# A change to a kernel

A Trainium2 kernel in Tile. Each change is traced through the code before it is run; then its result is given, and at the end why.

## The inputs

The reference program's inputs, by name, type and shape:

~~~text
x: float32 [64, 64, 256]
ctx_1024: float32 [64, 256, 256]
mask_BxS2_bf0: bool [64, 256]
L0_xattn_Wq: float32 [256, 256]
L0_xattn_bq: float32 [256]
L0_xattn_Wk: float32 [256, 256]
L0_xattn_bk: float32 [256]
L0_xattn_Wv: float32 [256, 256]
L0_xattn_bv: float32 [256]
L0_xattn_Wo: float32 [256, 256]
L0_xattn_bo: float32 [256]
L0_attn_Wq: float32 [256, 128]
L0_attn_Wk: float32 [256, 128]
L0_attn_Wg1: float32 [256, 16]
L0_attn_Wg2: float32 [16, 128]
L0_attn_Wv: float32 [256, 256]
L0_attn_Wg: float32 [256, 256]
L0_attn_bg: float32 [256]
L0_attn_Wo: float32 [256, 256]
L0_ffn_shared_gate: float32 [256, 704]
L0_ffn_shared_up: float32 [256, 704]
L0_ffn_shared_down: float32 [704, 256]
L0_ffn_routed_gate: float32 [7, 256, 704]
L0_ffn_routed_up: float32 [7, 256, 704]
L0_ffn_routed_down: float32 [7, 704, 256]
L0_ffn_Wr: float32 [256, 7]
L0_ffn_routing_bias: float32 [7]
~~~

## The kernel

This version passes the check below. Parts that the changes do not touch are left out, as marked.

~~~python
from contextlib import ExitStack
import numpy as np
import concourse.bass as bass
import concourse.tile as tile
from concourse import mybir
from concourse._compat import with_exitstack
F32 = mybir.dt.float32
U8 = mybir.dt.uint8
U32 = mybir.dt.uint32
I32 = mybir.dt.int32
F32R = mybir.dt.float32r
BF16 = mybir.dt.bfloat16
AF = mybir.ActivationFunctionType
ALU = mybir.AluOpType
PSUM = bass.MemoryType.PSUM
DRAM = bass.MemoryType.DRAM
P = 128
D = 256
NB = 64
SQ = 64
SK = 256
H = 16
TB = 512
TQ = 256
NT = 2
HID = 704
TT = 256
NTT = TT // P
NTILE = (2 * NB * SQ + 7 * (TT - 1)) // TT
NL, TL = 2, 2 * P
NU = NB * SQ // TL
SHARED_FIRST = 12
WK = 2 * HID
WCOLS = 2 * WK + 6 * D
WCUT = (0, WK, 2 * WK, WCOLS)
EPS = 1e-5
NEG = -(2.0 ** 127)
_CONST = [
    ("ident", P), ("rope", 3 * SK), ("causal", SK), ("causT", SQ), ("parity", 2), ("iota", 8), ("mean", P), ("head", H),
    ("ltri", P), ("tile_no", 64), ("slot_no", P + 1), ("token", NB * SQ // P),
]
_AT, _W = {}, 0
# ... lines 43 to 45 left out
def _constants():
    p = np.arange(P)
    c = {}
    c["ident"] = np.eye(P)
    inv = (np.float32(1.0) / np.float32(10000.0) ** (np.arange(0, 16, 2, dtype=np.float32) / np.float32(16))).astype(np.float32)
    t = (np.arange(SK, dtype=np.float32)[None, :] * inv[:, None]).astype(np.float32)
    cos, sin = np.cos(t)[(p // 8) % 8], np.sin(t)[(p // 8) % 8]
    c["rope"] = np.concatenate([-sin, cos, sin], 1)
    i = (p % SQ)[:, None]
    j = np.arange(SK)[None, :]
    c["causal"] = np.where(j - i >= SK - SQ + 1, NEG, 0.0)
    c["parity"] = ((p // 8) % 2)[:, None] == np.arange(2)[None, :]
    c["causT"] = c["causal"][0:SQ, P:].T
    c["iota"] = np.broadcast_to(np.arange(8)[None, :], (P, 8))
    c["mean"] = ((p // 8)[:, None] == (p // 8)[None, :]) / 16.0
    c["head"] = ((p // 8)[:, None] == np.arange(H)[None, :]) / 16.0
    c["ltri"] = p[:, None] < p[None, :]
    c["tile_no"] = np.broadcast_to(TT * np.arange(64)[None, :], (P, 64))
    c["slot_no"] = np.concatenate([np.broadcast_to(p[None, :], (P, P)), p[:, None]], 1)
    c["token"] = p[:, None] + P * np.arange(NB * SQ // P)[None, :] - NB * SQ
    main = np.concatenate([np.asarray(c[n], np.float32).reshape(P, w) for n, w in _CONST], 1)
    return np.ascontiguousarray(main)
@with_exitstack
def perceiver_layer(ctx: ExitStack, tc: tile.TileContext, a: dict, out: bass.AP):
    nc = tc.nc
    x = a["x"]
    keep = ctx.enter_context(tc.tile_pool(name="keep", bufs=1))
    def const(pool, name):
        lo, hi = _AT[name]
        t = pool.tile([P, hi - lo], F32, tag=f"c_{name}", name=f"c_{name}")
        nc.sync.dma_start(t, a["const"][:, lo:hi])
        return t
    def rows(pool, name, k=2):
        src = a[name]
        t = pool.tile([P, k, src.shape[1]], F32, tag=f"w_{name}", name=f"w_{name}")
        nc.sync.dma_start(t, src.rearrange("(k p) n -> p k n", p=P))
        return t
    def column(pool, name):
        t = pool.tile([P, 2], F32, tag=f"v_{name}", name=f"v_{name}")
        nc.sync.dma_start(t, a[name])
        return t
    def spread(pool, name):
        n = a[name].shape[0]
        t = pool.tile([P, n], F32, tag=f"s_{name}", name=f"s_{name}")
        nc.sync.dma_start(t, a[name].unsqueeze(0).to_broadcast([P, n]))
        return t
    ident = const(keep, "ident")
    eps = keep.tile([P, 1], F32, tag="eps", name="eps")
    nc.vector.memset(eps, EPS)
    dr = ctx.enter_context(tc.tile_pool(name="dram", bufs=1, space=DRAM))
    xn_d = dr.tile([NB * SQ + P, D], F32, tag="xn_d", name="xn_d")
    xs_d = dr.tile([NB * SQ, D], F32, tag="xs_d", name="xs_d")
    tiles = lambda t, lo, n: t[lo * P : (lo + n) * P, :].rearrange("(t p) d -> p t d", p=P)
    NG = NB * SQ // P
    logit = keep.tile([P, 7, NG], F32, tag="logit", name="logit")
    def split(hi, lo, src, eng):
        nc.scalar.copy(hi, src)
        eng.tensor_sub(lo, src, hi.bitcast(F32))
    half = keep.tile([P, NT], F32, tag="half", name="half")
    nc.vector.memset(half, -0.5)
    def layernorm(xb, xn, sb, nt=NT):
        st = sb.tile([P, NT, 6], F32, tag="ln_st", name="ln_st", bufs=2)
        mv = sb.tile([P, NT, 2], F32, tag="ln_mv", name="ln_mv", bufs=2)
        rs = sb.tile([P, NT], F32, tag="ln_rs", name="ln_rs", bufs=2)
        for t in range(nt):
            nc.vector.bn_stats(st[:, t, :], xb[:, t, :])
            nc.vector.bn_aggr(mv[:, t, :], st[:, t, :])
        nc.vector.tensor_scalar_add(rs[:, 0:nt], mv[:, 0:nt, 1], EPS)
        nc.gpsimd.tensor_tensor(rs[:, 0:nt], rs[:, 0:nt], half[:, 0:nt], ALU.pow)
        for t in range(nt):
            nc.vector.tensor_scalar(
                xn[:, t, :], xb[:, t, :], mv[:, t, 0:1], rs[:, t : t + 1], ALU.subtract, ALU.mult
            )
    la = ctx.enter_context(ExitStack())
    lw = la.enter_context(tc.tile_pool(name="law", bufs=1))
    ls = la.enter_context(tc.tile_pool(name="la", bufs=1))
    lp = la.enter_context(tc.tile_pool(name="lap", bufs=1, space=PSUM))
    ld = la.enter_context(tc.tile_pool(name="ladram", bufs=2, space=DRAM))
    def parts(shape, tag, pool, bufs=1):
        return tuple(
            pool.tile(shape, F32R, tag=f"{tag}_{s}", name=f"{tag}_{s}", bufs=bufs) for s in "hl"
        )
    def weight(name, pool, stage):
        n = a[name].shape[1]
        w = parts([P, 2, n], f"w_{name}", pool)
        t = stage[0].tile([P, 2, D], F32, tag=stage[1], name="w_st", bufs=stage[2])
        nc.sync.dma_start(t[:, :, 0:n], a[name].rearrange("(k p) n -> p k n", p=P))
        split(w[0], w[1], t[:, :, 0:n], nc.vector)
        return w
    def project(pt, w, cols, xT):
        i = 0
        for k in range(2):
            for u, v in ((0, 0), (1, 0), (0, 1)):
                nc.tensor.matmul(pt, w[u][:, k, cols], xT[v][:, k, :], start=(i == 0), stop=(i == 5))
                i += 1
    def project_rows(pt, xT, cols, w):
        i = 0
        for k in range(2):
            for u, v in ((0, 0), (0, 1), (1, 0)):
                nc.tensor.matmul(pt, xT[u][:, k, cols], w[v][:, k, :], start=(i == 0), stop=(i == 5))
                i += 1
    running, now = [], 0
    def spawn(steps, lag=0):
        running.append([now, steps, lag])
    def run_due():
        for r in list(running):
            while r[0] <= now:
                tc.cur_priority += r[2]
                wait = next(r[1], None)
                tc.cur_priority -= r[2]
                if wait is None:
                    running.remove(r)
                    break
                r[0] += wait
    class turns:
        pools, n = [], 0
        @classmethod
        def tile(cls, shape, dt, name):
            cls.n += 1
            pool, tag, bufs = cls.pools[cls.n % len(cls.pools)]
            return pool.tile(shape, dt, tag=tag, name=name, bufs=bufs)
    PM = 1
    LAG, LBANKS = 0, 2
    pace = [PM]
    VB, SB_, CY, CM = 4, 2, 1, 1
    QMUL, OADD = (1, 3, 5, 7), ()
    wl = {}
    done = [0]
    def linear_attention(u):
        one = lambda tag, bufs, shape=(P, TL): ls.tile(list(shape), F32, tag=tag, name=tag, bufs=bufs)
        two = lambda t: t.unsqueeze(1).to_broadcast([P, 2, TL])
        lps = lambda shape: turns.tile(shape, F32, name="l_ps")
        def turned(xn):
            pt = lps([P, 2, TL])
            for k in range(2):
                for t in range(NL):
                    nc.tensor.transpose(
                        pt[:, k, t * P : (t + 1) * P], xn[:, t, k * P : (k + 1) * P], ident
                    )
            return pt
        xn = one("xr", 2, (P, NL, D))
        nc.sync.dma_start(xn, tiles(xs_d, u * NL, NL))
        yield 2
        layernorm(xn, xn, ls, NL)
        yield 2
        xT = parts([P, 2, TL], "xT", ls, 2)
        split(xT[0], xT[1], turned(xn), nc.vector)
        yield 1
        st = one("l_st", 1, (P, 3, TL))
        k, q, g = (st[:, i, :] for i in range(3))
        sd = ld.tile([P, 3 * TL], F32, tag="sd", name="sd")
        pt = lps([P, 2, TL])
        project(pt[:, 0, :], wl["Wk"], slice(0, P), xT)
        project(pt[:, 1, :], wl["g12"], slice(0, P), xT)
        nc.scalar.mul(k, pt[:, 0, :], 8 ** -0.5)
        lt = one("l_t", 1)
        nc.scalar.activation(lt, pt[:, 1, :], AF.Abs)
        nc.vector.tensor_scalar_min(g, pt[:, 1, :], 0.0)
        nc.scalar.activation(lt, lt, AF.Exp, scale=-1.0)
        nc.scalar.activation(lt, lt, AF.Ln, bias=1.0)
        nc.vector.tensor_sub(g, g, lt)
        nc.scalar.activation(g, g, AF.Exp, scale=1.0 / 16.0)
        nc.vector.memset(g.rearrange("p (b s) -> p b s", s=SQ)[:, :, 0:1], 0.0)
        yield 1
        pt = lps([P, TL])
        project(pt, wl["Wq"], slice(0, P), xT)
        nc.scalar.copy(q, pt)
        nc.sync.dma_start(sd, st.rearrange("p i t -> p (i t)"))
        yield 1
        def load(d):
            t = one("l_vb", VB, (P, 3, TL))
            src = sd.rearrange("(h d) t -> h d t", d=8)[:, d, :]
            nc.sync.dma_start(
                t.rearrange("p i t -> p (i t)"), src.unsqueeze(1).to_broadcast([H, 8, 3 * TL])
            )
            return t
        loaded = {i: load(i) for i in range(VB - 1)}
        v = one("l_v", 2, (P, 2, TL))
        pt = lps([P, 2, TL])
        for c in range(2):
            project(pt[:, c, :], wl["Wv"], slice(c * P, (c + 1) * P), xT)
        nc.scalar.copy(v, pt)
        yield 1
        gate = one("l_gate", 2, (P, 2, TL))
        o = one("l_o", 2, (P, 2, TL))
        for d in range(8):
            if d + VB - 1 < 8:
                loaded[d + VB - 1] = load(d + VB - 1)
            t = loaded.pop(d)
            k, q, g = (t[:, i, :] for i in range(3))
            s = one("l_s", SB_, (P, 2, TL))
            nc.vector.tensor_mul(s, v, two(k))
            for c in range(2):
                nc.vector.tensor_tensor_scan(s[:, c, :], g, s[:, c, :], 0.0, ALU.mult, ALU.add)
            if d == 0:
                nc.gpsimd.tensor_mul(o, s, two(q))
            else:
                (nc.vector if d in QMUL else nc.gpsimd).tensor_mul(s, s, two(q))
                (nc.vector if d in OADD else nc.gpsimd).tensor_add(o, o, s)
            if d == 0:
                pt = lps([P, 2, TL])
                for c in range(2):
                    project(pt[:, c, :], wl["Wg"], slice(c * P, (c + 1) * P), xT)
                nc.vector.tensor_tensor(
                    gate, pt, wl["bg"].unsqueeze(2).to_broadcast([P, 2, TL]), ALU.add
                )
            if d == 2:
                nc.scalar.activation(gate, gate, AF.Silu)
            if d % 2 == 1:
                yield 1 + CY
        yield CM
        pt = lps([P, TL])
        for c in range(2):
            nc.tensor.matmul(pt, wl["mean"], o[:, c, :], start=(c == 0), stop=(c == 1))
        nc.vector.tensor_tensor(o, o, two(pt), ALU.subtract)
        sq = one("l_x", 1, (P, 2, TL))
        nc.scalar.activation(sq, o, AF.Square)
        nc.gpsimd.tensor_mul(o, o, gate)
        yield 1
        vt = lps([P, NL, H])
        for t in range(NL):
            for c in range(2):
                nc.tensor.matmul(
                    vt[:, t, :], sq[:, c, t * P : (t + 1) * P], wl["head"], start=(c == 0), stop=(c == 1)
                )
        y, z, w = (one(t, 1, (P, NL, H)) for t in ("n_y", "n_z", "n_w"))
        nc.vector.tensor_scalar_add(z, vt, EPS)
        nc.scalar.activation(y, z, AF.Ln)
        nc.scalar.activation(y, y, AF.Exp, scale=-0.5)
        nc.vector.tensor_mul(w, y, y)
        nc.vector.tensor_mul(w, w, z)
        nc.vector.tensor_scalar(w, w, -0.5, 1.5, ALU.mult, ALU.add)
        nc.vector.tensor_mul(y, y, w)
        ye = one("l_t", 1, (P, NL, P))
        nc.vector.tensor_copy(
            ye.rearrange("p t (h e) -> p t h e", e=8), y.unsqueeze(3).to_broadcast([P, NL, H, 8])
        )
        yield 1
        pt = lps([P, TL])
        for t in range(NL):
            nc.tensor.transpose(pt[:, t * P : (t + 1) * P], ye[:, t, :], ident)
        nc.vector.tensor_tensor(o, o, two(pt), ALU.mult)
        oT = parts([P, 2, TL], "xT", ls, 2)
        split(oT[0], oT[1], o, nc.gpsimd)
        xb = one("xb", 1, (P, NL, D))
        nc.sync.dma_start(xb, tiles(xs_d, u * NL, NL))
        yield 1
        pt = lps([P, NL, D])
        for t in range(NL):
            project_rows(pt[:, t, :], oT, slice(t * P, (t + 1) * P), wl["Wo"])
        nc.vector.tensor_tensor(xb, xb, pt, ALU.add)
        nc.sync.dma_start(tiles(xs_d, u * NL, NL), xb)
        yield 1
        layernorm(xb, xb, ls, NL)
        nc.sync.dma_start(tiles(xn_d, u * NL, NL), xb)
        yield 1
        xT = one("l_x", 1, (P, 2, TL))
        nc.scalar.copy(xT, turned(xb))
        yield 1
        pt = lps([P, NL, 8])
        for t in range(NL):
            for k in range(2):
                nc.tensor.matmul(
                    pt[:, t, 0:7], xT[:, k, t * P : (t + 1) * P], wl["r"][:, k, :],
                    start=(k == 0), stop=(k == 1),
                )
        nc.vector.tensor_tensor(
            logit[:, :, u * NL : (u + 1) * NL].rearrange("p e g -> p g e"), pt[:, :, 0:7],
            wl["rb"].unsqueeze(1).to_broadcast([P, NL, 7]), ALU.mult,
        )
    def load_linear_attention():
        for n in ("Wq", "Wk", "Wv", "Wg", "Wo"):
            wl[n] = weight(f"at_{n}", lw, (ls, "l_o", 2))
        wl["bg"] = column(lw, "at_bg")
        wl["mean"], wl["head"] = const(lw, "mean"), const(lw, "head")
        wl["r"], wl["rb"] = rows(lw, "ff_Wr"), spread(lw, "ff_rb")
        w = wl["g12"] = parts([P, 2, P], "w_g12", lw)
        g1 = ls.tile([16, D], F32, tag="l_o", name="g1", bufs=2)
        g2 = ls.tile([16, P], F32, tag="l_o", name="g2", bufs=2)
        nc.sync.dma_start(g1, a["at_Wg1T"])
        nc.sync.dma_start(g2, a["at_Wg2"])
        pt = turns.tile([P, 2, P], F32, name="g12_ps")
        for k in range(2):
            nc.tensor.matmul(pt[:, k, :], g1[:, k * P : (k + 1) * P], g2, start=True, stop=True)
        split(w[0], w[1], pt, nc.vector)
    units = [0, 0, 0]
    def linear_attention_unit(u):
        for n in linear_attention(u):
            yield n * pace[0]
        units[1] += 1
    def more_linear_attention(ready, pace):
        if units[0] < min(ready, NU) and now >= units[2]:
            spawn(linear_attention_unit(units[0]), LAG)
            units[0] += 1
            units[2] = now + pace
    with ExitStack() as mix:
        cw = mix.enter_context(tc.tile_pool(name="mixw", bufs=1, side="right"))
        sb = mix.enter_context(tc.tile_pool(name="mix", bufs=1, side="right"))
        ps = mix.enter_context(tc.tile_pool(name="mixps", bufs=2, space=PSUM, side="right"))
        dm = mix.enter_context(tc.tile_pool(name="mixdram", bufs=2, space=DRAM))
        EB = 4
        turns.pools = [(lp, "l", 1)]
        BANKS = dict(sc=2, pt=2, av=1, kv=1, q=1)
        def psum(shape, tag, name):
            return ps.tile(shape, F32, tag=tag, name=name, bufs=BANKS[tag])
        def normed_T(xn, tag):
            xT = parts([P, 2, TQ], tag, sb)
            for k in range(2):
                pt = psum([P, TQ], QT, "ln_ps")
                for t in range(TQ // P):
                    nc.tensor.transpose(pt[:, t * P : (t + 1) * P], xn[:, t, k * P : (k + 1) * P], ident)
                split(xT[0][:, k, :], xT[1][:, k, :], pt, nc.vector)
                yield 1
            return xT
        wq = weight("xa_Wq", cw, (sb, "pr", EB))
        bq = column(cw, "xa_bq")
        bk = column(cw, "xa_bk")
        rtab = const(cw, "rope")
        CB, OB = 2, 2
        KS, KG, VS, VG = 13, 1, 2, 0
        V_, G_ = nc.vector, nc.gpsimd
        KADD, KSUB, CSUB = V_, G_, G_
        QT, OT = "q", "q"
        NST = 3
        KA, KC = 96, 98
        kst = [cw.tile([P, 8, SK], F32R, tag=f"kst{i}", name=f"kst{i}") for i in range(NST)]
        qst = [cw.tile([P, 8, 2, SQ], F32R, tag=f"qst{i}", name=f"qst{i}") for i in range(NST)]
        for t in kst:
            nc.gpsimd.memset(t[96:98].bitcast(F32), 1.0)
        ctxs, cTs, vs, kds, qds = {}, {}, {}, {}, {}
        def load_ctx(bp):
            t = sb.tile([P, 2, 2 * SK], F32, tag="ctx", name="ctx")
            nc.sync.dma_start(t, a["ctxT"][bp])
            ctxs[bp] = t
        load_ctx(0)
        wk = weight("xa_Wk", cw, (sb, "pr", EB))
        wv = weight("xa_Wv", cw, (sb, "pr", EB))
        causal = const(cw, "causal")
        parity = const(cw, "parity")
        padT = cw.tile([P, 2, NB], F32, tag="padT", name="padT")
        m8 = sb.tile([NB, SK], U8, tag="pad", name="m8")
        nc.sync.dma_start(m8, a["mask"])
        mf = sb.tile([NB, SK], F32, tag="neg", name="mf", bufs=2)
        nc.vector.tensor_copy(mf, m8)
        pt = psum([P, 2, NB], "kv", "pad_ps")
        for c in range(2):
            nc.tensor.transpose(pt[:, c, :], mf[:, c * P : (c + 1) * P], ident[0:NB, 0:NB])
        nc.vector.tensor_copy(padT, pt)
        open_ = cw.tile([P, NB], F32, tag="open", name="open")
        nc.vector.tensor_scalar(open_, padT[:, 1, :], -1.0, 1.0, ALU.mult, ALU.add)
        nc.vector.tensor_scalar_mul(padT, padT, NEG)
        causT = const(cw, "causT")
        ident_r = cw.tile([P, P], F32R, tag="ident_r", name="ident_r")
        nc.vector.tensor_copy(ident_r, ident)
        def rope(w, b, xT, n, scale, order, dst, tag):
            nt = TQ if tag == "q" else TB
            r = nt // n
            T = sb.tile([P, 2, nt], F32, tag=f"T_{tag}", name="T")
            t2 = sb.tile([P, 2, nt], F32, tag=f"t2_{tag}", name="t2")
            v3 = lambda t: t.rearrange("p (r n) -> p r n", n=n)
            if tag == "q":
                part_of = lambda t, e: v3(t[:, e, :])
            else:
                part_of = lambda t, e: t.rearrange("p b (e t) -> p b e t", e=2)[:, :, e, :]
            for g, (o, d) in enumerate(((SK, T), (0, t2))):
                pt = psum([P, nt], QT if tag == "q" else tag, "qk_ps")
# ... lines 412 to 430 left out
        def queries(g):
            xn = sb.tile([P, TQ // P, D], F32, tag="xn", name="xn")
            nc.sync.dma_start(xn, tiles(x, g * TQ // P, TQ // P))
            yield 2
            layernorm(xn, xn, sb, TQ // P)
            yield 2
            xT = yield from normed_T(xn, "qT")
            qds[g] = dm.tile([3, 2, 16, 8, TQ], F32, tag="qd", name="qd", bufs=3)
            yield from rope(wq, bq, xT, SQ, 0.25, (0, 1, 0), qds[g], "q")
        def keys(bp):
            c = ctxs.pop(bp)
            cT = parts([P, 2, 2 * SK], "ctx", sb, CB)
            cTs[bp] = cT
            for k in range(2):
                split(cT[0][:, k, :], cT[1][:, k, :], c[:, k, :], CSUB)
            if bp + 1 < NB // 2:
                load_ctx(bp + 1)
            yield 2
            kds[bp] = dm.tile([2, 2, 2, 16, 8, SK], F32, tag="kd", name="kd", bufs=2)
            yield from rope(wk, bk, cT, SK, 1.0, (0, 1), kds[bp], "kv")
# ... lines 451 to 463 left out
        NV = 4
        vst = [cw.tile([P, 2, H, 17], F32, tag=f"vst{i}", name=f"vst{i}") for i in range(NV)]
        for t in vst:
            nc.gpsimd.memset(t, 1.0)
        av = ps.tile([P, 2, 2, 2, 2, 32], F32, tag="av", name="av", bufs=1)
# ... lines 469 to 471 left out
        def scores_begin(b):
# ... lines 473 to 481 left out
            if b % 2 == 0:
                qas[0] = sb.tile([KA, 8, 2 * SQ], F32, tag="qa", name="qa", bufs=1)
# ... lines 484 to 491 left out
            if b % 4 == 0:
                pads[0] = sb.tile([P, 4, SK], U8, tag="pad", name="pad")
# ... lines 494 to 497 left out
            neg = sb.tile([P, SK], F32, tag="neg", name="neg", bufs=2)
            nc.vector.scalar_tensor_tensor(neg, pad, NEG, causal, ALU.mult, ALU.min)
            cz = sb.tile([P, SQ], F32R, tag="cz", name="cz", bufs=3)
            nc.scalar.mul(cz, causT, open_[:, b : b + 1])
            mx = sb.tile([P, 8], F32, tag="mx", name="mx", bufs=2)
            negs[b], mxs[b] = (neg, cz), mx
        def maxima(b, g):
# ... lines 505 to 513 left out
            for i in range(2):
                n = 2 * g + i
                junk = sb.tile([P, SK], BF16, tag="junk", name="junk", bufs=2)
# ... lines 517 to 520 left out
        def maxima_rows(b):
            pt = psum([8, P], "sc", "mx_ps")
            nc.tensor.transpose(pt, mxs.pop(b), ident)
            mT = sb.tile([8, 2, P], F32R, tag="mT", name="mT", bufs=1)
            split(mT[:, 0, :], mT[:, 1, :], pt, nc.vector)
            md = dm.tile([2, 8, P], F32, tag="md", name="md")
            nc.sync.dma_start(md.rearrange("s n q -> n s q"), mT.bitcast(F32))
            nc.sync.dma_start(
                qst[b % NST][KA:KC].rearrange("s n h q -> s n (h q)").bitcast(F32), md
            )
        def exponentials(b, half, c2):
# ... lines 532 to 545 left out
            e = sb.tile([P, 4, P], F32, tag="pr", name="pr", bufs=EB)
            nc.scalar.activation(e, pt, AF.Exp, bias=padT[:, c2, b : b + 1])
            exps[b, half, c2] = e
        def values_part(b, half):
            v = vs[b]
            e = [exps.pop((b, half, c2)) for c2 in range(2)]
            for k in range(2):
                for c2 in range(2):
                    for j in range(4):
                        h = 4 * (2 * half + k) + j
                        nc.tensor.matmul(
                            av[32 * j : 32 * j + 17, b % 2, half, :, k, :], v[:, c2, h, :],
                            e[c2][:, h // 2 % 4, SQ * (h % 2) : SQ * (h % 2 + 1)],
                            start=(c2 == 0), stop=(c2 == 1), tile_position=(0, 32 * j),
                        )
        def values_over_sums(b):
            if b % 2 == 0:
                outs[b // 2] = sb.tile([P, 2, 2, SQ], F32, tag="ot", name="ot", bufs=OB)
            qd = sb.tile([P, 8, 32], F32, tag="qd", name="qd", bufs=1)
            nc.vector.transpose(qd.rearrange("p n d -> p (n d)"), av[:, b % 2].rearrange("p i s k q -> p (i s k q)"))
            rc = sb.tile([P, 8], F32, tag="rc", name="rc", bufs=2)
            nc.vector.reciprocal(rc, qd[:, :, 16])
            on = sb.tile([P, 8, 16], F32, tag="on", name="on", bufs=1)
            nc.vector.tensor_tensor(on, qd[:, :, 0:16], rc.unsqueeze(2).to_broadcast([P, 8, 16]), ALU.mult)
            nc.vector.transpose(outs[b // 2][:, :, b % 2, :], on.rearrange("p (i n) d -> p i (n d)", i=2))
        def attention_out(h):
            xb = sb.tile([P, D], F32, tag="xo", name="xo", bufs=2)
# ... lines 573 to 578 left out
            pt = psum([P, D], OT, "o_ps")
            project_rows(pt, on, slice(0, P), wo)
            nc.vector.tensor_tensor(xb, xb, pt, ALU.add)
            nc.sync.dma_start(xs_d[h * P : (h + 1) * P, :], xb)
            done[0] += 1
        def run_all(*steps):
            for f in steps:
                for _ in f:
                    pass
        run_all(queries(0), keys(0), keys(1))
        QS, CO, SB = 20, 8, 3
        S0, QP = 2, 4 * TQ // SQ
        LA_, LP = 48, 32
        wo = weight("xa_Wo", cw, (sb, "pr", EB))
        load_linear_attention()
        bo = spread(cw, "xa_bo")
        bv = column(cw, "xa_bv")
        wos = sb.tile([P, 2, D], F32, tag="pr", name="w_st", bufs=EB)
        nc.sync.dma_start(wos, a["xa_Wo"].rearrange("(k p) n -> p k n", p=P))
        bvb = sb.tile([P, 2, P], F32, tag="pr", name="bvb", bufs=EB)
        nc.vector.tensor_copy(bvb, bv.unsqueeze(2).to_broadcast([P, 2, P]))
        pt = psum([P, D], "kv", "bo_ps")
        for k in range(2):
            nc.tensor.matmul(pt, bvb[:, k, :], wos[:, k, :], start=(k == 0), stop=(k == 1))
        nc.vector.tensor_tensor(bo, bo, pt, ALU.add)
        at = {"q": 1, "k": 2, "v": 0}
        for now in range(-S0, 4 * NB + CO + 5):
            b, g = divmod(now, 4)
            c, k = divmod(now - CO, 4)
            if now >= CO + 2 and k % 2 == 0:
                d, part = (c, 0) if k == 2 else (c - 1, 1)
                if 0 <= d < NB:
                    values_part(d, part)
# ... lines 612 to 617 left out
            if 0 <= b < NB:
                maxima(b, g)
                if g == 3:
                    maxima_rows(b)
            if g == SB and 0 <= b + 1 < NB:
                scores_begin(b + 1)
            while at["v"] < NB // 2 and now >= 8 * at["v"] - VS:
                spawn(values(at["v"]))
                at["v"] += 1
            while at["k"] < NB // 2 and now >= 8 * at["k"] - KS:
                spawn(keys(at["k"]))
                at["k"] += 1
            while at["q"] < NB * SQ // TQ and now >= QP * at["q"] - QS:
                spawn(queries(at["q"]))
                at["q"] += 1
            if now >= LA_:
                more_linear_attention(done[0] // NL, LP)
            run_due()
        while done[0] < NG:
            now += 1
            run_due()
    lp2 = la.enter_context(tc.tile_pool(name="lap2", bufs=1, space=PSUM))
    turns.pools = [(lp, "l", 1), (lp2, "l", LBANKS - 1)]
    pace[0] = 1
    with ExitStack() as moe:
        wp = moe.enter_context(tc.tile_pool(name="moew", bufs=1, side="right"))
        sb = moe.enter_context(tc.tile_pool(name="moe", bufs=2, side="right"))
        ps = moe.enter_context(tc.tile_pool(name="moeps", bufs=2, space=PSUM, side="right"))
        more = {}
        turn_ps = lambda shape, name: turns.tile(shape, F32, name=name) if more else ps.tile(shape, F32, tag="l", name=name, bufs=1)
        def end_linear_attention():
            la.close()
            more["sb"] = moe.enter_context(tc.tile_pool(name="moe2", bufs=2))
            turns.pools = [(ps, "l", 1), (moe.enter_context(tc.tile_pool(name="moe2ps", bufs=1, space=PSUM)), "l", LBANKS)]
        iota = const(wp, "iota")
        ltri = const(wp, "ltri")
        tile_no = const(wp, "tile_no")
        slot_no = const(wp, "slot_no")
        token = const(wp, "token")
        zero = wp.tile([P, D], F32, tag="zero", name="zero")
        nc.vector.memset(zero, 0.0)
        nc.sync.dma_start(xn_d[NB * SQ :, :], zero)
        nc.sync.dma_start(out[NB * SQ :, :], zero)
        NS = NTILE * TT // P
        tokU = wp.tile([P, NS], U32, tag="tokU", name="tokU")
        slot_score = wp.tile([P, NS], F32, tag="slot_score", name="slot_score")
        expI = wp.tile([1, NTILE], I32, tag="expI", name="expI")
        def dispatch():
            one = lambda tag, shape, dt=F32: more["sb"].tile(shape, dt, tag=tag, name=tag, bufs=1)
            f2 = lambda t: t.rearrange("p e g -> p (e g)")
            over_e = lambda t: t.rearrange("p e g -> p g e")
            nc.scalar.activation(logit, logit, AF.Sigmoid)
            iota_b = iota[:, 0:7].unsqueeze(2).to_broadcast([P, 7, NG])
            iota_8 = one("d_iota", [P, 7, NG])
            nc.vector.tensor_scalar_add(iota_8, iota_b, -8.0)
# ... lines 673 to 676 left out
            for c in range(2):
                nc.vector.tensor_reduce(top[:, c, :], over_e(logit), mybir.AxisListType.X, ALU.max)
                nc.vector.tensor_tensor(
                    eq, logit, top[:, c, :].unsqueeze(1).to_broadcast([P, 7, NG]), ALU.is_equal
                )
                nc.vector.scalar_tensor_tensor(eq, eq, -8.0, iota_b, ALU.mult, ALU.add)
                nc.vector.tensor_reduce(idx, over_e(eq), mybir.AxisListType.X, ALU.min)
                nc.vector.tensor_tensor(
                    oh[c], iota_8, idx.unsqueeze(1).to_broadcast([P, 7, NG]), ALU.is_equal
                )
                if c == 0:
                    nc.vector.scalar_tensor_tensor(logit, oh[c], -2.0, logit, ALU.mult, ALU.add)
            yield
            any_ = one("d_any", [P, 7, NG], BF16)
# ... lines 691 to 694 left out
            nc.vector.memset(oneb, 1.0)
            before = turn_ps([P, 7, NG], "d_before")
            nc.tensor.matmul(f2(before), ltb, f2(any_), start=True, stop=True)
            tot_ps = turn_ps([P, 7, NG], "d_tot")
            nc.tensor.matmul(f2(tot_ps), oneb, f2(any_), start=True, stop=True)
            tot = one("d_tots", [P, 7, NG])
            nc.scalar.copy(tot, tot_ps)
            score = one("d_score", [P, 2, NG])
            den = one("d_den", [P, NG])
            nc.vector.tensor_add(den, top[:, 0, :], top[:, 1, :])
            nc.vector.reciprocal(den, den)
            nc.vector.tensor_tensor(score, top, den.unsqueeze(1).to_broadcast([P, 2, NG]), ALU.mult)
            yield
            keep1 = one("d_keep", [P, 7, NG])
            nc.vector.memset(keep1, 1.0)
            nc.vector.memset(keep1[:, :, 0:1], 0.0)
            incl = one("d_incl", [P, 7, NG])
            nc.vector.tensor_tensor_scan(f2(incl), f2(keep1), f2(tot), 0.0, ALU.mult, ALU.add)
            pos = one("d_pos", [P, 7, NG])
            nc.vector.tensor_sub(pos, incl, tot)
            nc.vector.tensor_add(pos, pos, before)
            KT = NB * SQ // TT + 1
# ... lines 717 to 748 left out
            for c in range(2):
                for g in range(0, NG, GC):
                    wide = lambda t, w: t[:, c, g : g + GC].unsqueeze(2).to_broadcast([P, GC, w])
                    no = lambda w: slot_no[:, 0:w].unsqueeze(1).to_broadcast([P, GC, w])
                    at_lo = more["sb"].tile([P, GC, P], F32, tag="d_atlo", name="d_atlo", bufs=2)
                    at_hi = more["sb"].tile([P, GC, NS], F32, tag="d_athi", name="d_athi", bufs=2)
                    row = more["sb"].tile([P, GC, 2, NS], F32, tag="d_row", name="d_row", bufs=2)
# ... lines 756 to 782 left out
        WHI = nc.scalar.copy
        def weights(src):
# ... lines 785 to 788 left out
            for i in range(3):
                n = WCUT[i + 1] - WCUT[i]
                t = sb.tile([P, n], F32, tag=f"w_st{i}", name=f"w_st{i}", bufs=1)
                nc.sync.dma_start(t, src[:, WCUT[i] : WCUT[i + 1]])
                st.append(t)
            def split():
                for i in range(3):
                    n = WCUT[i + 1] - WCUT[i]
                    for j in range(2):
                        s = slice(j * (n // 2), (j + 1) * (n // 2))
                        d = slice(WCUT[i] + s.start, WCUT[i] + s.stop)
                        WHI(hi[:, d], st[i][:, s])
                        nc.vector.tensor_sub(lo[:, d], st[i][:, s], hi[:, d].bitcast(F32))
                        yield
            return hi, lo, split()
        def rows_T(r, nt):
            n = nt * P
            xh = sb.tile([P, 2, TT], F32R, tag="xh", name="xh")
            xl = sb.tile([P, 2, TT], F32R, tag="xl", name="xl")
            for k in range(2):
                pt = turn_ps([P, TT], "x_ps")
                for t in range(nt):
                    nc.tensor.transpose(pt[:, t * P : (t + 1) * P], r[t][:, k * P : (k + 1) * P], ident)
                nc.scalar.copy(xh[:, k, 0:n], pt[:, 0:n])
                nc.vector.tensor_sub(xl[:, k, 0:n], pt[:, 0:n], xh[:, k, 0:n].bitcast(F32))
            return xh, xl
        def hidden(w, x, n):
            (wh, wl), (xh, xl) = w, x
            hh = sb.tile([P, 6, TT], F32R, tag="hh", name="hh")
            hl = sb.tile([P, 5, TT], F32R, tag="hl", name="hl")
            def project(pt, at):
                i = 0
                for k in range(2):
                    o = slice(k * WK + at, k * WK + at + P)
                    for a_, b_ in ((wh, xh), (wl, xh), (wh, xl)):
                        nc.tensor.matmul(
                            pt[:, 0:n], a_[:, o], b_[:, k, 0:n], start=(i == 0), stop=(i == 5)
                        )
                        i += 1
            for c in range(5):
                pgu = ps.tile([P, 2, TT], F32, tag="pg", name="pg", bufs=4)
# ... lines 830 to 832 left out
                h = sb.tile([P, TT], F32, tag="h", name="h")
# ... lines 834 to 838 left out
            pm = ps.tile([P, 2, TT], F32, tag="pg", name="pg", bufs=4)[:, 0, :]
            project(pm, 1280)
            h = sb.tile([P, TT], F32, tag="h", name="h")
# ... lines 842 to 847 left out
        def down(w, h, nt, sink):
            (wh, wl), (hh, hl) = w, h
            for t0 in range(0, nt, 2):
                m = min(2, nt - t0)
                po = ps.tile([P, 2, D], F32, tag="po", name="po", bufs=1)
# ... lines 853 to 863 left out
        def shared_tile(t0, nt):
            r = sb.tile([P, NTT, D], F32, tag="rows", name="rows", bufs=2)
            nc.sync.dma_start(r[:, 0:nt, :], tiles(xn_d, t0, nt))
            def sink(t, m, po):
                xb = sb.tile([P, 2, D], F32, tag="xb", name="xb", bufs=2)
                nc.sync.dma_start(xb[:, 0:m, :], tiles(xs_d, t0 + t, m))
                nc.vector.tensor_tensor(xb[:, 0:m, :], xb[:, 0:m, :], po[:, 0:m, :], ALU.add)
                nc.sync.dma_start(tiles(out, t0 + t, m), xb[:, 0:m, :])
            return [r[:, t, :] for t in range(nt)], sink
        def routed_tile(i):
            r = sb.tile([P, NTT, D], F32, tag="rows", name="rows", bufs=2)
# ... lines 875 to 877 left out
            def sink(t0, m, po):
                y = more["sb"].tile([P, 2, D], F32, tag="y", name="y", bufs=3)
                for t in range(t0, t0 + m):
                    s = i * NTT + t
                    nc.scalar.mul(y[:, t - t0, :], po[:, t - t0, :], slot_score[:, s : s + 1])
                    nc.gpsimd.indirect_dma_start(
                        out=out, out_offset=at(t), in_=y[:, t - t0, :], in_offset=None, compute_op=ALU.add
                    )
            return [r[:, t, :] for t in range(NTT)], sink
        ADV, LPB, RC, RES = 2, 7, 0, 10
# ... lines 888 to 890 left out
        def load_weights(j):
            kind, x, _ = jobs[j]
            if kind == "s":
                return weights(a["ff_shared"])
            e = nc.sync.value_load(expI[0:1, x : x + 1], min_val=0, max_val=6)
            return weights(a["ff_routed"][bass.ds(e, 1)].rearrange("o p f -> p (o f)"))
        def load_rows(j):
            kind, x, _ = jobs[j]
            if kind == "r":
                return routed_tile(x)
            while units[1] * NL < x[0] + x[1] or j >= RES and not more:
                advance(1)
            return shared_tile(*x)
        def advance(n):
            nonlocal now
            for _ in range(n):
                now += 1
                more_linear_attention(NU, LPB)
                run_due()
            if units[1] == NU and not more:
                end_linear_attention()
                side.append(dispatch())
# ... lines 913 to 948 left out
def _laid_out(v):
# ... lines 950 to 954 left out
    def expert(g, u, d):
        n = g.shape[0]
        gu = np.concatenate([g[:, :, :640], u[:, :, :640], u[:, :, 640:], g[:, :, 640:]], 2)
        gu = gu.reshape(n, 2, P, WK).transpose(0, 2, 1, 3).reshape(n, P, 2 * WK)
        d = np.concatenate([d, d[:, 640:]], 1).reshape(n, 6, P, D).transpose(0, 2, 1, 3)
        return np.concatenate([gu, d.reshape(n, P, 6 * D)], 2)
    L = {
# ... lines 962 to 981 left out
def kernel(**inputs):
# ... lines 983 to 986 left out
    for name, t in _laid_out(inputs).items():
        arrays[f"in_{name}"] = t
        aps[name] = nc.dram_tensor(
            f"in_{name}", t.shape, U8 if t.dtype == bool else mybir.dt.from_np(t.dtype), kind="ExternalInput"
        ).ap()
    out = nc.dram_tensor("out_0", (NB * SQ + P, D), F32, kind="ExternalOutput").ap()
# ... lines 993 to 997 left out
~~~

## The check

Each version is built for the chip and then run in the instruction-level simulator with its race detector on. The run must end, and the outputs must be finite and agree with the reference within bounds. A version can fail by a data race, a semaphore race, a deadlock, NaN or inf, wrong values, a read of memory that it has not written, or a refusal by the build. The simulator fills memory that was never written with NaN and refuses most reads of bytes that still belong to an earlier tile. Tile gives a tile its slot at its first write; tiles of one tag take their slots in the order in which the code first writes them, while other ready work may be reordered; a deadlock over slots is found when the kernel is built.

## Change 1, to the kernel above

~~~diff
--- before.py
+++ after.py
@@ -34,9 +34,10 @@
 WCOLS = 2 * WK + 6 * D
 WCUT = (0, WK, 2 * WK, WCOLS)
 EPS = 1e-5
+LOG_EXP = "natural_log_exp_and_others"
 NEG = -(2.0 ** 127)
 _CONST = [
-    ("ident", P), ("rope", 3 * SK), ("causal", SK), ("causT", SQ), ("parity", 2), ("iota", 8), ("mean", P), ("head", H),
+    ("ident", P), ("rope", 3 * SK), ("causal", SK), ("causT", SQ), ("parity", 2), ("iota", 8), ("mean", P),
     ("ltri", P), ("tile_no", 64), ("slot_no", P + 1), ("token", NB * SQ // P),
 ]
 _AT, _W = {}, 0
@@ -58,7 +59,6 @@
     c["causT"] = c["causal"][0:SQ, P:].T
     c["iota"] = np.broadcast_to(np.arange(8)[None, :], (P, 8))
     c["mean"] = ((p // 8)[:, None] == (p // 8)[None, :]) / 16.0
-    c["head"] = ((p // 8)[:, None] == np.arange(H)[None, :]) / 16.0
     c["ltri"] = p[:, None] < p[None, :]
     c["tile_no"] = np.broadcast_to(TT * np.arange(64)[None, :], (P, 64))
     c["slot_no"] = np.concatenate([np.broadcast_to(p[None, :], (P, P)), p[:, None]], 1)
@@ -157,83 +157,98 @@
                     running.remove(r)
                     break
                 r[0] += wait
-    class turns:
-        pools, n = [], 0
-        @classmethod
-        def tile(cls, shape, dt, name):
-            cls.n += 1
-            pool, tag, bufs = cls.pools[cls.n % len(cls.pools)]
-            return pool.tile(shape, dt, tag=tag, name=name, bufs=bufs)
-    PM = 1
-    LAG, LBANKS = 0, 2
+    banks = []
+    turn = [0, 0]
+    def add_bank(pool):
+        banks.append(pool.tile([P, 2, TL], F32, tag="l", name="l", bufs=1))
+    def lane_ps(lane, shape):
+        turn[lane] += 1
+        t = banks[turn[lane] % len(banks)][:, lane, :]
+        n = int(np.prod(shape[1:]))
+        return t[:, 0:n] if len(shape) == 2 else t[:, 0:n].rearrange("p (a b) -> p a b", b=shape[2])
+    add_bank(lp)
+    PM, LAG = 1, 0
     pace = [PM]
-    VB, SB_, CY, CM = 4, 2, 1, 1
+    VB, SB_, CY, CM = 3, 2, 1, 1
     QMUL, OADD = (1, 3, 5, 7), ()
+    after = [False]
     wl = {}
     done = [0]
     def linear_attention(u):
-        one = lambda tag, bufs, shape=(P, TL): ls.tile(list(shape), F32, tag=tag, name=tag, bufs=bufs)
+        lane = u % 2
+        one = lambda tag, shape, bufs=1: ls.tile(shape, F32, tag=f"{tag}{lane}", name=tag, bufs=bufs)
         two = lambda t: t.unsqueeze(1).to_broadcast([P, 2, TL])
-        lps = lambda shape: turns.tile(shape, F32, name="l_ps")
-        def turned(xn):
-            pt = lps([P, 2, TL])
-            for k in range(2):
-                for t in range(NL):
-                    nc.tensor.transpose(
-                        pt[:, k, t * P : (t + 1) * P], xn[:, t, k * P : (k + 1) * P], ident
-                    )
+        lps = lambda shape=[P, TL]: lane_ps(lane, shape)
+        def turned(xn, k):
+            pt = lps()
+            for t in range(NL):
+                nc.tensor.transpose(pt[:, t * P : (t + 1) * P], xn[:, t, k * P : (k + 1) * P], ident)
             return pt
-        xn = one("xr", 2, (P, NL, D))
+        xn = one("x", [P, NL, D])
         nc.sync.dma_start(xn, tiles(xs_d, u * NL, NL))
         yield 2
         layernorm(xn, xn, ls, NL)
         yield 2
-        xT = parts([P, 2, TL], "xT", ls, 2)
-        split(xT[0], xT[1], turned(xn), nc.vector)
+        xT = parts([P, 2, TL], f"xT{lane}", ls)
+        for i in range(2):
+            split(xT[0][:, i, :], xT[1][:, i, :], turned(xn, i), nc.vector)
         yield 1
-        st = one("l_st", 1, (P, 3, TL))
+        st = one("vb", [P, 3, TL], VB)
         k, q, g = (st[:, i, :] for i in range(3))
         sd = ld.tile([P, 3 * TL], F32, tag="sd", name="sd")
-        pt = lps([P, 2, TL])
-        project(pt[:, 0, :], wl["Wk"], slice(0, P), xT)
-        project(pt[:, 1, :], wl["g12"], slice(0, P), xT)
-        nc.scalar.mul(k, pt[:, 0, :], 8 ** -0.5)
-        lt = one("l_t", 1)
-        nc.scalar.activation(lt, pt[:, 1, :], AF.Abs)
-        nc.vector.tensor_scalar_min(g, pt[:, 1, :], 0.0)
-        nc.scalar.activation(lt, lt, AF.Exp, scale=-1.0)
-        nc.scalar.activation(lt, lt, AF.Ln, bias=1.0)
-        nc.vector.tensor_sub(g, g, lt)
-        nc.scalar.activation(g, g, AF.Exp, scale=1.0 / 16.0)
+        pt = lps()
+        project(pt, wl["g12"], slice(0, P), xT)
+        lt = one("t", [P, 2, TL])
+        if after[0]:
+            nc.scalar.preload_act_table_set(LOG_EXP)
+        nc.scalar.activation(lt[:, 0, :], pt, AF.Abs)
+        nc.scalar.activation(lt[:, 1, :], pt, AF.Relu, scale=-1.0)
+        nc.scalar.activation(lt[:, 0, :], lt[:, 0, :], AF.Exp, scale=-1.0)
+        nc.scalar.activation(lt[:, 0, :], lt[:, 0, :], AF.Ln, bias=1.0)
+        nc.gpsimd.tensor_add(lt[:, 0, :], lt[:, 0, :], lt[:, 1, :])
+        nc.scalar.activation(g, lt[:, 0, :], AF.Exp, scale=-1.0 / 16.0)
         nc.vector.memset(g.rearrange("p (b s) -> p b s", s=SQ)[:, :, 0:1], 0.0)
         yield 1
-        pt = lps([P, TL])
+        pt = lps()
+        project(pt, wl["Wk"], slice(0, P), xT)
+        nc.scalar.mul(k, pt, 8 ** -0.5)
+        yield 1
+        pt = lps()
         project(pt, wl["Wq"], slice(0, P), xT)
         nc.scalar.copy(q, pt)
         nc.sync.dma_start(sd, st.rearrange("p i t -> p (i t)"))
         yield 1
         def load(d):
-            t = one("l_vb", VB, (P, 3, TL))
+            t = one("vb", [P, 3, TL], VB)
             src = sd.rearrange("(h d) t -> h d t", d=8)[:, d, :]
             nc.sync.dma_start(
                 t.rearrange("p i t -> p (i t)"), src.unsqueeze(1).to_broadcast([H, 8, 3 * TL])
             )
             return t
         loaded = {i: load(i) for i in range(VB - 1)}
-        v = one("l_v", 2, (P, 2, TL))
-        pt = lps([P, 2, TL])
+        v = one("v", [P, 2, TL])
         for c in range(2):
-            project(pt[:, c, :], wl["Wv"], slice(c * P, (c + 1) * P), xT)
-        nc.scalar.copy(v, pt)
+            pt = lps()
+            project(pt, wl["Wv"], slice(c * P, (c + 1) * P), xT)
+            nc.scalar.copy(v[:, c, :], pt)
         yield 1
-        gate = one("l_gate", 2, (P, 2, TL))
-        o = one("l_o", 2, (P, 2, TL))
+        gate = one("gate", [P, 2, TL])
+        for c in range(2):
+            pt = lps()
+            project(pt, wl["Wg"], slice(c * P, (c + 1) * P), xT)
+            nc.scalar.activation(gate[:, c, :], pt, AF.Silu, bias=wl["bg"][:, c : c + 1])
+        if not after[0]:
+            nc.scalar.preload_act_table_set(LOG_EXP)
+        xb = one("x", [P, NL, D])
+        nc.sync.dma_start(xb, tiles(xs_d, u * NL, NL))
+        yield 1
+        o = one("o", [P, 2, TL])
         for d in range(8):
-            if d + VB - 1 < 8:
-                loaded[d + VB - 1] = load(d + VB - 1)
+            if d > 0 and d + VB - 2 < 8:
+                loaded[d + VB - 2] = load(d + VB - 2)
             t = loaded.pop(d)
             k, q, g = (t[:, i, :] for i in range(3))
-            s = one("l_s", SB_, (P, 2, TL))
+            s = one("s", [P, 2, TL], SB_)
             nc.vector.tensor_mul(s, v, two(k))
             for c in range(2):
                 nc.vector.tensor_tensor_scan(s[:, c, :], g, s[:, c, :], 0.0, ALU.mult, ALU.add)
@@ -242,65 +257,43 @@
             else:
                 (nc.vector if d in QMUL else nc.gpsimd).tensor_mul(s, s, two(q))
                 (nc.vector if d in OADD else nc.gpsimd).tensor_add(o, o, s)
-            if d == 0:
-                pt = lps([P, 2, TL])
-                for c in range(2):
-                    project(pt[:, c, :], wl["Wg"], slice(c * P, (c + 1) * P), xT)
-                nc.vector.tensor_tensor(
-                    gate, pt, wl["bg"].unsqueeze(2).to_broadcast([P, 2, TL]), ALU.add
-                )
-            if d == 2:
-                nc.scalar.activation(gate, gate, AF.Silu)
             if d % 2 == 1:
                 yield 1 + CY
         yield CM
-        pt = lps([P, TL])
-        for c in range(2):
-            nc.tensor.matmul(pt, wl["mean"], o[:, c, :], start=(c == 0), stop=(c == 1))
-        nc.vector.tensor_tensor(o, o, two(pt), ALU.subtract)
-        sq = one("l_x", 1, (P, 2, TL))
+        def mean(x):
+            pt = lps()
+            for c in range(2):
+                nc.tensor.matmul(pt, wl["mean"], x[:, c, :], start=(c == 0), stop=(c == 1))
+            return pt
+        nc.vector.tensor_tensor(o, o, two(mean(o)), ALU.subtract)
+        sq = one("s", [P, 2, TL], SB_)
         nc.scalar.activation(sq, o, AF.Square)
         nc.gpsimd.tensor_mul(o, o, gate)
         yield 1
-        vt = lps([P, NL, H])
+        var = mean(sq)
+        lt = one("t", [P, 2, TL])
+        y, w = lt[:, 0, :], lt[:, 1, :]
+        nc.scalar.activation(y, var, AF.Ln, bias=eps)
+        nc.scalar.activation(y, y, AF.Exp, scale=-0.5)
+        nc.vector.scalar_tensor_tensor(w, y, -0.5, y, ALU.mult, ALU.mult)
+        nc.vector.scalar_tensor_tensor(w, var, EPS, w, ALU.add, ALU.mult)
+        nc.vector.scalar_tensor_tensor(y, w, 1.5, y, ALU.add, ALU.mult)
+        nc.vector.tensor_tensor(o, o, two(y), ALU.mult)
+        oT = parts([P, 2, TL], f"xT{lane}", ls)
+        split(oT[0], oT[1], o, nc.gpsimd)
+        yield 2
         for t in range(NL):
-            for c in range(2):
-                nc.tensor.matmul(
-                    vt[:, t, :], sq[:, c, t * P : (t + 1) * P], wl["head"], start=(c == 0), stop=(c == 1)
-                )
-        y, z, w = (one(t, 1, (P, NL, H)) for t in ("n_y", "n_z", "n_w"))
-        nc.vector.tensor_scalar_add(z, vt, EPS)
-        nc.scalar.activation(y, z, AF.Ln)
-        nc.scalar.activation(y, y, AF.Exp, scale=-0.5)
-        nc.vector.tensor_mul(w, y, y)
-        nc.vector.tensor_mul(w, w, z)
-        nc.vector.tensor_scalar(w, w, -0.5, 1.5, ALU.mult, ALU.add)
-        nc.vector.tensor_mul(y, y, w)
-        ye = one("l_t", 1, (P, NL, P))
-        nc.vector.tensor_copy(
-            ye.rearrange("p t (h e) -> p t h e", e=8), y.unsqueeze(3).to_broadcast([P, NL, H, 8])
-        )
-        yield 1
-        pt = lps([P, TL])
-        for t in range(NL):
-            nc.tensor.transpose(pt[:, t * P : (t + 1) * P], ye[:, t, :], ident)
-        nc.vector.tensor_tensor(o, o, two(pt), ALU.mult)
-        oT = parts([P, 2, TL], "xT", ls, 2)
-        split(oT[0], oT[1], o, nc.gpsimd)
-        xb = one("xb", 1, (P, NL, D))
-        nc.sync.dma_start(xb, tiles(xs_d, u * NL, NL))
-        yield 1
-        pt = lps([P, NL, D])
-        for t in range(NL):
-            project_rows(pt[:, t, :], oT, slice(t * P, (t + 1) * P), wl["Wo"])
-        nc.vector.tensor_tensor(xb, xb, pt, ALU.add)
+            pt = lps([P, D])
+            project_rows(pt, oT, slice(t * P, (t + 1) * P), wl["Wo"])
+            nc.vector.tensor_tensor(xb[:, t, :], xb[:, t, :], pt, ALU.add)
         nc.sync.dma_start(tiles(xs_d, u * NL, NL), xb)
         yield 1
         layernorm(xb, xb, ls, NL)
         nc.sync.dma_start(tiles(xn_d, u * NL, NL), xb)
         yield 1
-        xT = one("l_x", 1, (P, 2, TL))
-        nc.scalar.copy(xT, turned(xb))
+        xT = one("s", [P, 2, TL], SB_)
+        for i in range(2):
+            nc.scalar.copy(xT[:, i, :], turned(xb, i))
         yield 1
         pt = lps([P, NL, 8])
         for t in range(NL):
@@ -315,16 +308,16 @@
         )
     def load_linear_attention():
         for n in ("Wq", "Wk", "Wv", "Wg", "Wo"):
-            wl[n] = weight(f"at_{n}", lw, (ls, "l_o", 2))
+            wl[n] = weight(f"at_{n}", lw, (ls, "s0", SB_))
         wl["bg"] = column(lw, "at_bg")
-        wl["mean"], wl["head"] = const(lw, "mean"), const(lw, "head")
+        wl["mean"] = const(lw, "mean")
         wl["r"], wl["rb"] = rows(lw, "ff_Wr"), spread(lw, "ff_rb")
         w = wl["g12"] = parts([P, 2, P], "w_g12", lw)
-        g1 = ls.tile([16, D], F32, tag="l_o", name="g1", bufs=2)
-        g2 = ls.tile([16, P], F32, tag="l_o", name="g2", bufs=2)
+        g1 = ls.tile([16, D], F32, tag="s0", name="g1", bufs=SB_)
+        g2 = ls.tile([16, P], F32, tag="s0", name="g2", bufs=SB_)
         nc.sync.dma_start(g1, a["at_Wg1T"])
         nc.sync.dma_start(g2, a["at_Wg2"])
-        pt = turns.tile([P, 2, P], F32, name="g12_ps")
+        pt = lane_ps(0, [P, 2, P])
         for k in range(2):
             nc.tensor.matmul(pt[:, k, :], g1[:, k * P : (k + 1) * P], g2, start=True, stop=True)
         split(w[0], w[1], pt, nc.vector)
@@ -344,7 +337,6 @@
         ps = mix.enter_context(tc.tile_pool(name="mixps", bufs=2, space=PSUM, side="right"))
         dm = mix.enter_context(tc.tile_pool(name="mixdram", bufs=2, space=DRAM))
         EB = 4
-        turns.pools = [(lp, "l", 1)]
         BANKS = dict(sc=2, pt=2, av=1, kv=1, q=1)
         def psum(shape, tag, name):
             return ps.tile(shape, F32, tag=tag, name=name, bufs=BANKS[tag])
@@ -637,18 +629,23 @@
             now += 1
             run_due()
     lp2 = la.enter_context(tc.tile_pool(name="lap2", bufs=1, space=PSUM))
-    turns.pools = [(lp, "l", 1), (lp2, "l", LBANKS - 1)]
+    add_bank(lp2)
+    after[0] = True
     pace[0] = 1
     with ExitStack() as moe:
         wp = moe.enter_context(tc.tile_pool(name="moew", bufs=1, side="right"))
         sb = moe.enter_context(tc.tile_pool(name="moe", bufs=2, side="right"))
         ps = moe.enter_context(tc.tile_pool(name="moeps", bufs=2, space=PSUM, side="right"))
         more = {}
-        turn_ps = lambda shape, name: turns.tile(shape, F32, name=name) if more else ps.tile(shape, F32, tag="l", name=name, bufs=1)
+        free = [(ps, "l")]
+        def turn_ps(shape, name):
+            turn[0] += 1
+            pool, tag = free[turn[0] % len(free)]
+            return pool.tile(shape, F32, tag=tag, name=name, bufs=1)
         def end_linear_attention():
             la.close()
             more["sb"] = moe.enter_context(tc.tile_pool(name="moe2", bufs=2))
-            turns.pools = [(ps, "l", 1), (moe.enter_context(tc.tile_pool(name="moe2ps", bufs=1, space=PSUM)), "l", LBANKS)]
+            free.extend((moe.enter_context(tc.tile_pool(name=f"moeps{i}", bufs=1, space=PSUM)), "l") for i in range(2))
         iota = const(wp, "iota")
         ltri = const(wp, "ltri")
         tile_no = const(wp, "tile_no")
~~~

### Trace

1. The diff, in order.
 - `LOG_EXP` added; const `head` (16 columns) removed from `_CONST` and from `_constants`.
 - `turns` removed. `banks`, `turn`, `add_bank` and `lane_ps` added: one persistent [P, 2, 256] F32 tile per bank, half `lane` to units with `u % 2 == lane`.
 - `VB` 4 to 3; `after` flag added.
 - `linear_attention`: SBUF tags get a lane suffix, mostly with bufs=1. `xn` and `xb` share `x{lane}`; `xT` and `oT` share `xT{lane}_h/_l`; `st` joins `vb{lane}`; `sq` and the last `xT` join `s{lane}`.
 - Gate arithmetic and norm rewritten; `preload_act_table_set` added; Wg projection and `xb` load moved before the d loop.
 - `load_linear_attention` stages in `s0`; g12 uses `lane_ps(0, ...)`.
 - `add_bank(lp2)`, `after[0] = True`; `turn_ps` rotates over `free`, extended by two one-bank pools.

2. PSUM count. The bank tile is 2·256·4 = 2048 B, one bank. Mix: 2+2+1+1+1 = 7, plus `lp` 1 = 8. Moe: `pg` 4, `po` 1, `l` 1, `lp` 1, `lp2` 1 = 8; after `la.close()` two banks return and two pools take them. It fits.

3. Can lane 1's `start` matmul clear the written bits of a half-finished lane 0 group in the same bank? Per the Trainium skill's PSUM page, `first_mm` clears the whole bank's bits in the quadrants that the matmul writes, but not its data. Every group (`project`, `project_rows`, `mean`, the logits) opens and closes between two yields, so traced groups do not interleave. Both halves are one tensor, so accesses from different engines are serialized by bank and TensorE instructions keep queue order. Finished sums keep their data. No fault seen.

4. Shapes: `lane_ps(0, [P,2,P])` takes 256 columns, `[P,NL,8]` takes 16, `[P,D]` takes 256. All lie within one half.

5. Gate maths: min(x,0) − ln(1+e^−|x|) equals −(relu(−x) + ln(1+e^−|x|)), and the new Exp uses scale −1/16. Norm: w = −0.5y², then (var+EPS)·w, then (w+1.5)·y. This matches the old Newton step. `mean` has 1/16 over pairs of 8-row groups summed over c, giving the variance already spread over each head's rows. GpSimd's new add reads only SBUF. The values agree.

6. SBUF: each lane holds x 2, xT 4, vb 9, t 2, v 2, gate 2, o 2, s 4 = 27 KiB; two lanes hold 54 KiB against about 48 before. The mix and moe totals include tiles on omitted lines (attention_out, weights, dispatch), so no total can be formed.

7. `preload_act_table_set`: the Trainium skill does not say how this call behaves. It describes table sets and `natural_log_exp_and_others` holding both exp and ln. No verdict rests on it.

8. Now slots at bufs=1. Ticks of one unit at pace 1, from the yields:
 - t0 `xn` first written (tag x)
 - t2 layernorm
 - t4 `xT` written
 - t5 g, t6 k, t7 q and `sd`
 - t8 loads, `v`
 - t9 gate, `xb` first written (tag x)
 - t10, t12, t14, t16 the d pairs; t18 only `yield CM`
 - t19 mean and square
 - t20 norm, `oT` written (tag xT); `yield 2`
 - t22 `project_rows`, `xb` add, store
 - t23 layernorm
 - t24 `turned(xb)`
 - t25 logits

9. Do two units of one lane overlap? In mix, `LP = 32` puts same-lane starts 64 ticks apart against a length of 25. They do not. A single unit alone: `xn` is last read at t4, before `xb` at t9; `xT` is last read by Wg at t9, before `oT` at t20. Tag vb: `st` releases after the sd store, and load(0), load(1) take the other two slots. load(2) is traced at d=1 and needs `st`'s slot, already free. No cycle in mix.

10. In moe, `advance` calls `more_linear_attention(NU, LPB)` each tick with `LPB` = 7, so units start 7 ticks apart and units of one lane 14 apart, below 25. Are units left? NU = 4096/256 = 16. Mix spawns at `now >= 48` every 32 ticks up to 268: 48, 80, 112, 144, 176, 208, 240, at most 7 units. At least nine start in moe: units 7, 8, 9 and so on. Units 7 and 9 share lane 1.

11. Set unit 7's start to 0; unit 9 starts at 14. Traced first writes:
 - tag `x1`: xn(7) at 0, xb(7) at 9, xn(9) at 14, xb(9) at 23.
 - tag `xT1_h/_l`: xT(7) at 4, xT(9) at 14+4 = 18, oT(7) at 20.
 Each has one slot. Tiles of one tag are first written in code order, so xT(9) takes its slot ahead of oT(7), and xn(9) comes after xb(7).

12. Does anything let one of these go? Following the needs:
 - xn(9)'s DMA needs xb(7) released. Its last reader is `turned(xb, i)` at 24.
 - That reader needs `nc.vector.tensor_tensor(xb[:, t, :], xb[:, t, :], pt, ALU.add)`, whose `pt` comes from `project_rows(pt, oT, ...)`, so it needs oT(7).
 - oT(7) needs the `xT1` slot, which follows xT(9): written, read through its Wg projection, released.
 - xT(9) is written from `turned(xn, i)`, which needs xn(9).
 The ring closes: xn(9) → xb(7) → oT(7) → xT(9) → xn(9). No other buffer exists, and reordering of ready work frees none of them.

13. Could the tick order differ? `run_due` runs each generator once its time is at or below `now`, and `now` rises one at a time in `advance`. 18 precedes 20 whatever job called `advance`; `LAG` is 0. The wait loop `while units[1] * NL < x[0] + x[1]` only keeps advancing, tracing still more units. The old code kept `xr` and `xb` as separate tags, which broke exactly the xn-to-xb edge.

14. Remaining place: `turn_ps` now returns to the same pool every third call, and the visible `d_before` and `d_tot` fall in different banks. dispatch's other users are partly left out, so nothing is concluded there.

15. Weighing: the slot ring in lane 1 between units 7 and 9 is fixed by trace order and holds on every schedule; slots are assigned at build, so it should be met there, before any simulation. Space and the preload call are lesser, unproved risks of a refusal. The forecast is a deadlock over slots.

Verdict before the run: it deadlocks (chance of passing: 5 in 100).

### Result

The version deadlocked.

~~~text
DeadlockException: Deadlock detected!
Tile x_12975 (needed by I-12976, InstDMACopy from kernel.py::188) is waiting for a slot of tag 'x1' of pool 'la' (bufs=1); all of that tag's slots are held by x_12797.
Tile x_13225 (needed by I-13226, InstDMACopy from kernel.py::188) is waiting for a slot of tag 'x0' of pool 'la' (bufs=1); all of that tag's slots are held by x_13043.
If the tiles on a line above must be live at the same time, raise bufs= for their tag or give some of them another tag.
  line 990, in kernel: with tile.TileContext(nc, schedule_with_timeline_sim=True) as tc:
~~~

## Trying a fix

Step 12 found this ring. Line 188 is the `xn` load: `x_12975` waits on `x_12797` in `x1`, and `x_13225` waits on `x_13043` in `x0`, so both lanes close it. A repair must end each lane's unit before its next starts; pacing permits three or more in flight.

~~~diff
--- before.py
+++ after.py
@@ -328,5 +328,5 @@
         units[1] += 1
     def more_linear_attention(ready, pace):
-        if units[0] < min(ready, NU) and now >= units[2]:
+        if units[0] < min(ready, NU, units[1] + 2) and now >= units[2]:
             spawn(linear_attention_unit(units[0]), LAG)
             units[0] += 1
~~~

`units[1]` counts finished units, which finish in order, so unit u starts only after unit u-2 is traced to its end. Each lane's first writes then follow the last uses of that lane's earlier tiles, in `x`, `xT` and `t` alike, with no added SBUF or PSUM. The remaining units take more ticks, so `dispatch` starts later; the wait at `RES` should cover that. Space, `preload_act_table_set` and the new gate values remain unproved. Chance of passing: 73 in 100.

The patched version passed the check.

The run confirms the cap as a cure for the slot ring, and with it the rest of the change for this check; it was not run on a chip. After the mix it gives up a third and fourth unit in flight. "A repair must end each lane's unit" is too strong: the message itself offers more `bufs=` or other tags, untried. That `RES` covers a later `dispatch` rested partly on left-out lines.

## Why change 1 failed

Tiles of one tag take slots in the order of their first writes in the code, here with bufs=1, so merging tags ties a unit's late tiles to a later unit's early ones. Before the change `xr` and `xb` were separate tags, so the next `xn` never waited for an earlier `xb` to give up its slot; `xT` had two buffers.

On a chip. The build stops while the instructions are being ordered, so no program exists and nothing reaches a chip.

The trace in hindsight. The forecast was right, and by the real cause. Steps 10 to 12 decided it, and they hold on a recount.

The result settles that the build stops in a deadlock over the x slots, and shows a waiting xn tile in each lane, where the trace followed only lane 1. The message does not show the xT half of the ring, nor that the first pair is units 7 and 9; both come from the code.

The patched version leaves the buffers, banks and `preload_act_table_set` as they are, so the lesser doubts about space and that call also close for this check. Steps 6 and 14 touched left-out lines and concluded nothing from them.

To carry over. When early and late tiles of a pipelined unit share one tag, compare the spacing of units sharing that tag with the unit's length in every phase of the kernel. If more units overlap than the tag's buffers can clearly serve, write out the first writes in code order and look for a ring of waits through the slots of every tag involved and the data between the tiles.
